# A change to a kernel

A Trainium2 kernel in raw Bass. Each change is traced through the code before it is run; then its result is given, and at the end why.

## The inputs

The reference program's inputs, by name, type and shape:

~~~text
x: float32 [32, 64, 128]
ctx_1024: float32 [32, 64, 128]
L0_xattn_W_Q: float32 [16, 128, 8]
L0_xattn_W_K: float32 [16, 128, 8]
L0_xattn_W_V: float32 [16, 128, 8]
L0_xattn_g_w: float32 [128, 128]
L0_xattn_g_b: float32 [128]
L0_xattn_out_w: float32 [128, 128]
L0_xattn_out_b: float32 [128]
L0_ffn_Wg: float32 [128, 8]
L0_ffn_bg: float32 [8]
L0_ffn_W1: float32 [8, 128, 512]
L0_ffn_b1: float32 [8, 512]
L0_ffn_W2: float32 [8, 512, 128]
L0_ffn_b2: float32 [8, 128]
~~~

## The kernel

This version passes the check below. Parts that the changes do not touch are left out, as marked.

~~~python
from contextlib import ExitStack
import numpy as np
import concourse.bass as bass
from concourse import mybir
F32 = mybir.dt.float32
BF16 = mybir.dt.bfloat16
F16 = mybir.dt.float16
I32 = mybir.dt.int32
ALU = mybir.AluOpType
ACT = mybir.ActivationFunctionType
AX = mybir.AxisListType
P = 128
BATCH, SEQ, D = 32, 64, 128
HEADS, HD = 16, 8
TOKENS = BATCH * SEQ
TILES = TOKENS // P
UNIT = 2 * P
UNITS = TOKENS // UNIT
PARTS = [(0, 4), (4, 8), (8, 12), (12, 14), (14, 16)]
EARLY_ROUTED = 12
PIECES = [0, UNIT, 2 * UNIT, 4 * UNIT, 6 * UNIT, 8 * UNIT]
PIECE_OF = [0, 1, 2, 2, 3, 3, 4, 4]
SWAPS = 3
UB = UNIT // SEQ
GROUPS = 4
GH = HEADS // GROUPS
Q = 32
QUARTER = TOKENS // 4
QT = TILES // 4
EXPERTS, HIDDEN = 8, 512
HC = HIDDEN // P
PAIRS = TILES + EXPERTS - 1
ROW = 2 * D + EXPERTS + 1
PACK = 2 * EXPERTS
EPS = 1e-5
STRIPS = 2
SW = GH * HD // STRIPS
CONST_PARTS = [("centre_all", P), ("rotary_k", 2 * SEQ), ("rotary_q", 2 * SEQ), ("head_in_group", GH), ("head_parity", STRIPS), ("eps", 1),
# ... lines 39 to 44 left out
CONST_WIDTH = _at
ROTARY_FROM = CONST_AT["rotary_k"][0]
CENTRE_FROM = CONST_AT["centre"][0]
EARLY_CONSTS = CONST_AT["head_mean"][0]
BEFORE_IDENT = CONST_AT["ident"][0]
ATTN_WEIGHTS = ["q", "q_pair_swapped", "k", "k_pair_swapped", "gate", "v_transposed", "out_plain"]
WIDE = D + EXPERTS
def build(nc, x, x_t, ctx, w_attn, w_out, g_b, out_b, w_gate, b_gate, w1, b1, w2, b2, consts, out):
    stack = ExitStack()
    with stack:
        def sb(name, shape, dt=F32):
            return stack.enter_context(nc.sbuf_tensor(name, shape, dt))
        def bank(name):
            return stack.enter_context(nc.psum_tensor(name, [P, 512], F32))[:, :]
        def sem(name):
            return stack.enter_context(nc.semaphore(name))
        token_rows = nc.dram_tensor("token_rows", [TOKENS, ROW], F32, kind="Internal").ap()
        cst = sb("cst", [P, BEFORE_IDENT])
        wat = sb("wat", [P, len(ATTN_WEIGHTS), P])
        wq_centred = sb("wq_centred", [P, 2, P])
        wgv_centred = sb("wgv_centred", [P, 2, P])
        to_x1 = sb("to_x1", [P, WIDE])
        out_wide = sb("out_wide", [P, WIDE])
# ... lines 68 to 72 left out
        router_w = sb("router_w", [P, EXPERTS])
# ... lines 74 to 85 left out
        q_parts = sb("q_parts", [P, 2, UNIT])
        k_parts = sb("k_parts", [P, 2, UNIT])
# ... lines 88 to 154 left out
        score_banks = stack.enter_context(nc.psum_tensor("score_banks", [P, GROUPS, 512], F32))
        product_banks = stack.enter_context(nc.psum_tensor("product_banks", [P, 2, 512], F32))
        bank_x, bank_y = bank("bank_x"), bank("bank_y")
# ... lines 158 to 162 left out
        y_banks = [product_banks[:, r, :] for r in range(2)]
        def const(name, *dims):
            at, width = CONST_AT[name]
            part = to_x1[:, 0:D] if name == "ident" else cst[:, at:at + width]
            if dims:
                part = part.rearrange("p (a b) -> p a b", a=dims[0])
            return part
# ... lines 170 to 177 left out
        warm_zeroed = sem("warm_zeroed")
        strips_zeroed, xb_done, late_xb_done = map(sem, ("strips_zeroed", "xb_done", "late_xb_done"))
        dve_step = sem("dve_step")
        floors_done = sem("floors_done")
        var_done, halves_set, var_eps_done, rstd_done = map(sem, ("var_done", "halves_set", "var_eps_done", "rstd_done"))
        wq_done, wq_copied, wgv_done, wgv_copied = map(sem, ("wq_done", "wq_copied", "wgv_done", "wgv_copied"))
        q_done, k_done, gv_done = map(sem, ("q_done", "k_done", "gv_done"))
        q_rotated, k_rotated, q_summed, k_summed = map(sem, ("q_rotated", "k_rotated", "q_summed", "k_summed"))
        qk_done, qk_copied, k_multiplied = map(sem, ("qk_done", "qk_copied", "k_multiplied"))
        qh_done, late_qh_done, values_copied, gv_copied = map(sem, ("qh_done", "late_qh_done", "values_copied", "gv_copied"))
        last_gate_projected, last_gate_copied = map(sem, ("last_gate_projected", "last_gate_copied"))
        gate_biased, gate_done = map(sem, ("gate_biased", "gate_done"))
        scores_done, sim_done, av_done = map(sem, ("scores_done", "sim_done", "av_done"))
        even_done, ret_done = map(sem, ("even_done", "ret_done"))
        squared, last_squared, hvar_done, hstd_done, hrstd_done = map(
            sem, ("squared", "last_squared", "hvar_done", "hstd_done", "hrstd_done"))
        gate_rstd_done, last_gate_rstd_done = map(sem, ("gate_rstd_done", "last_gate_rstd_done"))
        turned, attn_done, proj_done, x1_done = map(sem, ("turned", "attn_done", "proj_done", "x1_done"))
        var2_done, std2_done, rstd2_done, xn2_done = map(sem, ("var2_done", "std2_done", "rstd2_done", "xn2_done"))
        below_done, powers_done, weight_done = map(sem, ("below_done", "powers_done", "weight_done"))
        converted, chosen_done, ranks_done, tiles_done, lanes_done = map(
            sem, ("converted", "chosen_done", "ranks_done", "tiles_done", "lanes_done"))
        inverse_done, indices_done, pairs_known = map(sem, ("inverse_done", "indices_done", "pairs_known"))
        rows_out, weights_out = map(sem, ("rows_out", "weights_out"))
        got = [sem(f"got{t}") for t in range(TILES)]
# ... lines 203 to 206 left out
        START = 2
# ... lines 208 to 210 left out
        def _(sp):
            x_tiles = x.rearrange("(t p) d -> p t d", p=P)
            def load_x(c):
                sp.dma_start(x_all[:, QT * c:QT * c + QT, :], x_tiles[:, QT * c:QT * c + QT, :]).then_inc(x_in[c], 16)
            def load_xT(c):
                cols = slice(PIECES[c], PIECES[c + 1])
                sp.dma_start(xT[:, cols], x_t[:, cols]).then_inc(xT_in[c], 16)
            def load_ctx(c):
                cols = slice(PIECES[c], PIECES[c + 1])
                sp.dma_start(ctxT[:, cols], ctx[:, cols]).then_inc(ctx_in[c], 16)
            def swap_pairs(m):
                b = m % SWAPS
                sp.wait_ge(qk_copied, m - 1)
                for odd in range(2):
                    sp.dma_start(qk[b][odd:P:2, 1, :], qk[b][1 - odd:P:2, 0, :]).then_inc(swapped[b], 16)
            sp.dma_start(wat[:, 0:2, :], w_attn[:, 0:2, :]).then_inc(q_w_in, 16)
            load_ctx(0)
            load_xT(0)
            load_ctx(1)
            load_xT(1)
            sp.dma_start(wat[:, 4:7, :], w_attn[:, 4:7, :]).then_inc(late_w_in, 16)
            load_x(0)
            load_xT(2)
            load_ctx(2)
            load_x(1)
            load_xT(3)
            load_ctx(3)
            load_x(2)
            load_xT(4)
            load_ctx(4)
            load_x(3)
            sp.dma_start(gate_bias[:, :], g_b.partition_broadcast(P)).then_inc(gate_bias_in, 16)
            swap_pairs(2)
            sp.dma_start(out_bias[:, :], out_b).then_inc(out_bias_in, 16)
            sp.dma_start(router_bias[:, :], b_gate.partition_broadcast(P)).then_inc(bias_in, 16)
            sp.dma_start(router_w[:, :], w_gate).then_inc(bias_in, 16)
            sp.dma_start(out_wide[:, 0:D], w_out).then_inc(bias_in, 16)
            swap_pairs(3)
            sp.dma_start(cst[:, EARLY_CONSTS:BEFORE_IDENT], consts[:, EARLY_CONSTS:BEFORE_IDENT]).then_inc(late_consts_in, 16)
            sp.dma_start(to_x1[:, 0:D], consts[:, BEFORE_IDENT:CONST_WIDTH]).then_inc(late_consts_in, 16)
            part = EXPERTS * HIDDEN // 4
            for m in range(4, UNITS):
                swap_pairs(m)
                cols = slice(part * (m - 4), part * (m - 3))
                sp.dma_start(w1_all[:, cols], w1[:, cols]).then_inc(expert_w_in, 16)
                sp.dma_start(w2_all[:, cols], w2[:, cols]).then_inc(expert_w_in, 16)
            sp.dma_start(b1_all[:, :], b1).then_inc(expert_w_in, 16)
            sp.dma_start(b2_all[:, :], b2.partition_broadcast(P)).then_inc(expert_w_in, 16)
            row_tiles = token_rows.rearrange("(t p) r -> p t r", p=P)
            for g, (first, end) in enumerate(PARTS):
# ... lines 261 to 266 left out
        def _(pool):
# ... lines 268 to 272 left out
            def multiply_k(m):
                b = m % SWAPS
                pool.wait_ge(swapped[b], 32 * ((m - 2) // SWAPS + 1))
                pool.wait_ge(k_summed, m)
                pool.tensor_tensor(k_parts[:, :, :].rearrange("p s (b i) -> p s b i", b=UB),
                                   qk[b][:, :, UNIT:2 * UNIT].rearrange("p s (b i) -> p s b i", b=UB),
                                   const("rotary_k", 2).unsqueeze(2).broadcast_to([P, 2, UB, SEQ]), ALU.mult
                                   ).then_inc(k_multiplied, 1)
            def add_k(m):
                if m < 2:
                    pool.wait_ge(k_rotated, m + 1)
                else:
                    pool.wait_ge(k_multiplied, m - 1)
                    pool.wait_ge(scores_done, m - 1)
                pool.tensor_tensor(k_sum[m % 2][:, :], k_parts[:, 0, :], k_parts[:, 1, :], ALU.add).then_inc(k_summed, 1)
            def add_q(m):
                pool.wait_ge(q_rotated, m + 1)
                if m >= 2:
                    pool.wait_ge(qh_done, m - 1)
                pool.tensor_tensor(q_sum[m % 2][:, :], q_parts[:, 0, :], q_parts[:, 1, :], ALU.add).then_inc(q_summed, 1)
            def add_gate_bias(m):
                if m == 0:
                    pool.wait_ge(gate_bias_in, 16)
                if m < UNITS - 1:
                    pool.wait_ge(gv_copied, m + 1)
                else:
                    pool.wait_ge(last_gate_copied, 1)
                pool.tensor_tensor(gate[:, 2 * m:2 * m + 2, :], gate[:, 2 * m:2 * m + 2, :],
                                   gate_bias[:, :].unsqueeze(1).broadcast_to([P, 2, D]), ALU.add).then_inc(gate_biased, 1)
            def roots(c):
                tiles = slice(QT * c, QT * c + QT)
                pool.wait_ge(var_done, c + 1)
                pool.tensor_scalar(var_eps[:, tiles], mean_var[:, tiles, 1], EPS, None, ALU.add).then_inc(var_eps_done, 1)
                pool.wait_ge(var_eps_done, c + 1)
                pool.wait_ge(halves_set, 1)
                pool.tensor_tensor(rstd[:, tiles], var_eps[:, tiles], minus_half[:, :], ALU.pow).then_inc(rstd_done, 1)
            def add_out_bias(c):
                pool.wait_ge(xT_in[c + 1], 16)
                pool.wait_ge(out_bias_in, 16)
                cols = slice(QUARTER * c, QUARTER * c + QUARTER)
                pool.tensor_scalar(xT_plus_b[:, cols], xT[:, cols], out_bias[:, 0:1], None, ALU.add
                                   ).then_inc(late_xb_done, 1)
            def square(g):
                cols = slice(QUARTER * g, QUARTER * g + QUARTER)
                pool.wait_ge(ret_done, 2 * g + 2)
                pool.tensor_tensor(squares[:, cols], retT[:, cols], retT[:, cols], ALU.mult).then_inc(squared, 1)
            def scale_gate(g):
                first, end = PARTS[g]
                pool.wait_ge(hrstd_done, g + 1)
                pool.wait_ge(gate_done, end // 2)
                pool.tensor_tensor(gate_rstd[:, first:end, :].rearrange("p t (h d) -> p t h d", d=HD),
                                   gate[:, first:end, :].rearrange("p t (h d) -> p t h d", d=HD),
                                   head_rstd[:, first:end, :].unsqueeze(3).broadcast_to([P, end - first, HEADS, HD]),
                                   ALU.mult).then_inc(gate_rstd_done, 1)
            def normalise2(g):
                pool.wait_ge(rstd2_done, g + 1)
                for t in range(*PARTS[g]):
                    last = pool.tensor_scalar(rows[:, t, 0:D], rows[:, t, D:2 * D], rstd2[:, t:t + 1], shift2[:, t:t + 1],
                                              ALU.mult, ALU.add)
                last.then_inc(xn2_done, 1)
            add_k(0)
            add_q(0)
            add_k(1)
            add_q(1)
            roots(0)
            for m in range(UNITS - 2):
                multiply_k(m + 2)
                add_k(m + 2)
                add_q(m + 2)
                if m % 2 == 0:
                    roots(m // 2 + 1)
                if m == 0:
                    add_gate_bias(0)
                add_gate_bias(m + 1)
                if m in (3, 5):
                    square((m - 3) // 2)
            add_gate_bias(UNITS - 1)
            add_out_bias(2)
            square(2)
            add_out_bias(3)
            for g in range(4):
                scale_gate(g)
            for g in range(len(PARTS)):
                normalise2(g)
            last_row = pool.to_reg(TOKENS - 1)
            pool.wait_ge(indices_done, 1)
            pool.wait_ge(rows_out, 16 * len(PARTS))
            pool.wait_ge(weights_out, 16)
            for t in range(TILES):
# ... lines 362 to 372 left out
        def _(act):
            act.dma_start(cst[:, 0:ROTARY_FROM], consts[:, 0:ROTARY_FROM]).then_inc(centre_in, 16)
            act.dma_start(wat[:, 2:4, :], w_attn[:, 2:4, :]).then_inc(k_w_in, 16)
            act.dma_start(cst[:, ROTARY_FROM:CENTRE_FROM], consts[:, ROTARY_FROM:CENTRE_FROM]).then_inc(rotary_in, 16)
            act.dma_start(cst[:, CENTRE_FROM:EARLY_CONSTS], consts[:, CENTRE_FROM:EARLY_CONSTS]).then_inc(causal_in, 16)
            act.wait_ge(warm_zeroed, 1)
            nc.scalar.activation(unused[:, 0:1], warm[:, 0:1], ACT.Silu)
            head_mask = const("head_in_group")
            head_parity = const("head_parity")
            def split_q(m, planes):
                act.wait_ge(q_summed, m + 1)
                if m >= 2:
                    act.wait_ge(scores_done, m - 1)
                for g in planes:
                    last = nc.scalar.activation(q_heads[m % 2][:, g, :], q_sum[m % 2][:, :], ACT.Copy,
                                                scale=head_mask[:, g:g + 1])
                if GH - 1 in planes or m == 0:
                    last.then_inc(qh_done, 1)
            def copy_values(m):
                if m < 2:
                    act.wait_ge(strips_zeroed, 2)
                else:
                    act.wait_ge(av_done, 2 * (m - 1))
                act.wait_ge(gv_done, m + 1)
                into = strips[m % 2][:, :].rearrange("k (s w) -> k s w", s=STRIPS)[:, :, 0:UNIT]
                return nc.scalar.activation(
                    into.rearrange("k s (r f) -> k s r f", f=Q)[:, :, :, 0:SW],
                    bank_y[:, UNIT:2 * UNIT].rearrange("k (r s f) -> k s r f", s=STRIPS, f=SW), ACT.Copy
                    ).then_inc(values_copied, 1)
            def copy_gate(m, bank):
                act.wait_ge(rstd_done, m // 2 + 1)
                for j in range(2):
                    tile = 2 * m + j
                    last = nc.scalar.activation(gate[:, tile, :], bank[:, P * j:P * j + P], ACT.Copy,
                                                scale=rstd[:, tile:tile + 1])
                return last
            def close_gate(m):
                act.wait_ge(gate_biased, m + 1)
                nc.scalar.activation(gate[:, 2 * m:2 * m + 2, :], gate[:, 2 * m:2 * m + 2, :], ACT.Silu).then_inc(gate_done, 1)
            def copy_qk(m):
                act.wait_ge(qk_done, m - 1)
                if m - SWAPS >= 2:
                    act.wait_ge(k_multiplied, m - SWAPS - 1)
                    act.wait_ge(q_rotated, m - SWAPS + 1)
                nc.scalar.activation(qk[m % SWAPS][:, 0, :], bank_x, ACT.Copy).then_inc(qk_copied, 1)
            def even_heads(m):
                act.wait_ge(av_done, 2 * m + 2)
                if m >= 1:
                    act.wait_ge(ret_done, m)
                nc.scalar.activation(ret_sum[:, :].rearrange("p (b n) -> p b n", b=2), product_banks[:, :, 0:P],
                                     ACT.Copy, scale=head_parity[:, 0:1]).then_inc(even_done, 1)
            def square_unit(m):
                cols = slice(UNIT * m, UNIT * m + UNIT)
                act.wait_ge(ret_done, m + 1)
                nc.scalar.activation(squares[:, cols], retT[:, cols], ACT.Square).then_inc(last_squared, 1)
            def head_roots(g):
                act.wait_ge(hvar_done, max(g + 1, 2))
                act.wait_ge(floors_done, 1)
                for t in range(*PARTS[g]):
                    last = nc.scalar.activation(head_std[:, t, :], var_banks[g][:, HEADS * t:HEADS * t + HEADS], ACT.Sqrt,
                                                bias=head_eps[:, t:t + 1])
                last.then_inc(hstd_done, 1)
            def copy_x1(u):
                act.wait_ge(proj_done, u + 1)
                nc.scalar.activation(rows[:, 2 * u:2 * u + 2, D:2 * D + EXPERTS],
                                     x1_banks[u % 3].rearrange("p (j d) -> p j d", d=WIDE), ACT.Copy).then_inc(x1_done, 1)
            def roots2(g):
                first, end = PARTS[g]
                act.wait_ge(var2_done, g + 1)
                nc.scalar.activation(std2[:, first:end], mean_var2[:, first:end, 1], ACT.Sqrt, bias=const("eps")
                                     ).then_inc(std2_done, 1)
            act.wait_ge(wq_done, 1)
            nc.scalar.activation(wq_centred[:, :, :], score_banks[:, 1, 0:UNIT].rearrange("p (s f) -> p s f", s=2), ACT.Copy
                                 ).then_inc(wq_copied, 1)
            act.wait_ge(rotary_in, 16)
            split_q(0, range(GH // 2))
            act.wait_ge(wgv_done, 1)
            nc.scalar.activation(wgv_centred[:, :, :], bank_x[:, 0:UNIT].rearrange("p (s f) -> p s f", s=2), ACT.Copy
                                 ).then_inc(wgv_copied, 1)
            split_q(1, range(GH - 1))
            copy_values(0)
            copy_qk(2)
            split_q(1, range(GH - 1, GH))
            copy_gate(0, bank_y).then_inc(gv_copied, 1)
            for m in range(UNITS - 1):
                if m >= 1:
                    split_q(m + 1, range(GH // 2))
                    even_heads(m - 1)
                    split_q(m + 1, range(GH // 2, GH - 1))
                if m + 3 < UNITS:
                    copy_qk(m + 3)
                if m >= 1:
                    split_q(m + 1, range(GH - 1, GH))
                if m < UNITS - 2:
                    copy_values(m + 1)
                    copy_gate(m + 1, bank_y).then_inc(gv_copied, 1)
                else:
                    copy_values(m + 1)
                    nc.scalar.activation(out_wide[:, D:WIDE], bank_y[:, 0:EXPERTS], ACT.Copy).then_inc(gv_copied, 1)
                if m == UNITS - 3:
                    act.wait_ge(last_gate_projected, 1)
                    copy_gate(UNITS - 1, bank_x)
                    nc.scalar.activation(to_x1[:, D:WIDE], bank_x[:, UNIT:UNIT + EXPERTS], ACT.Copy
                                         ).then_inc(last_gate_copied, 1)
                close_gate(m)
            close_gate(UNITS - 1)
            nc.scalar.activation(unused[:, 1:2], warm[:, 0:1], ACT.Sqrt)
            head_roots(0)
            even_heads(UNITS - 2)
            head_roots(1)
            square_unit(UNITS - 2)
            head_roots(2)
            even_heads(UNITS - 1)
            square_unit(UNITS - 1)
            act.wait_ge(late_consts_in, 32)
            nc.scalar.activation(before_ones[:, 0, :], const("before"), ACT.Copy).then_inc(converted, 1)
            head_roots(3)
            head_roots(4)
# ... lines 491 to 497 left out
            roots2(2)
            nc.scalar.activation(before_ones[:, 1, :], const("ones"), ACT.Copy).then_inc(converted, 1)
            nc.scalar.activation(iota_h[:, :], const("iota"), ACT.Copy).then_inc(converted, 1)
            nc.scalar.activation(token_h[:, :], const("token_number"), ACT.Copy).then_inc(converted, 1)
            roots2(3)
            roots2(4)
# ... lines 504 to 520 left out
        def _(dve):
            steps = [0]
            def step(ins):
                steps[0] += 1
                ins.then_inc(dve_step, 1)
                return steps[0]
            def chain(ins):
                dve.wait_ge(dve_step, step(ins))
            nc.vector.memset(warm[:, :], 0.0).then_inc(warm_zeroed, 1)
            def statistics(first, end):
                c = first // QT
                dve.wait_ge(x_in[c], 16)
                for t in range(first, end):
                    last = nc.vector.bn_stats(stats[:, t, :], x_all[:, t, :])
                chain(last)
                for t in range(first, end):
                    last = nc.vector.bn_aggr(mean_var[:, t, :], stats[:, t, :])
                if end == QT * c + QT:
                    last.then_inc(var_done, 1)
            def head_floor():
                dve.wait_ge(var_done, 4)
                nc.vector.tensor_scalar(head_eps[:, :], mean_var[:, :, 1], EPS, EPS, ALU.add, ALU.mult).then_inc(floors_done, 1)
            def add_out_bias(first, end):
                cols = slice(UNIT * first, UNIT * end)
                dve.wait_ge(out_bias_in, 16)
                for c in range(3):
                    dve.wait_ge(xT_in[c], 16)
                nc.vector.tensor_scalar(xT_plus_b[:, cols], xT[:, cols], out_bias[:, 0:1], None, ALU.add).then_inc(xb_done, 1)
            rotary = [const(f"rotary_{x}", 2).unsqueeze(2).broadcast_to([P, 2, UB, SEQ]) for x in "qk"]
            head_mask = const("head_in_group")
            head_parity = const("head_parity")
            def rotate(parts, bank, table):
                return nc.vector.tensor_tensor(
                    parts[:, :, :].rearrange("p s (b i) -> p s b i", b=UB),
                    bank[:, :].rearrange("p (s b i) -> p s b i", s=2, b=UB), table, ALU.mult)
            def rotate_k(m):
                dve.wait_ge(k_done, m + 1)
                dve.wait_ge(k_summed, m)
                rotate(k_parts, (bank_x, product_banks[:, 0, :])[m], rotary[1]).then_inc(k_rotated, 1)
            def rotate_q(m):
                if m < 2:
                    dve.wait_ge(q_done, m + 1)
                dve.wait_ge(q_summed, m)
                if m < 2:
                    rotate(q_parts, (bank_y, product_banks[:, 1, :])[m], rotary[0]).then_inc(q_rotated, 1)
                else:
                    dve.wait_ge(swapped[m % SWAPS], 32 * ((m - 2) // SWAPS + 1))
                    nc.vector.tensor_tensor(q_parts[:, :, :].rearrange("p s (b i) -> p s b i", b=UB),
                                            qk[m % SWAPS][:, :, 0:UNIT].rearrange("p s (b i) -> p s b i", b=UB),
                                            rotary[0], ALU.mult).then_inc(q_rotated, 1)
            def mask_scores(m, j):
                dve.wait_ge(scores_done, m + 1)
                if m >= 1:
                    dve.wait_ge(av_done, 2 * (m - 1) + j + 1)
                nc.vector.tensor_tensor(
                    sim[j][:, :, :].rearrange("p r (g i) -> p r g i", i=SEQ),
                    score_banks[:, :, UNIT * j:UNIT * j + UNIT].rearrange("p r (g i) -> p r g i", i=SEQ),
                    const("causal").unsqueeze(1).unsqueeze(1).broadcast_to([P, GROUPS, GH, SEQ]), ALU.mult
                    ).then_inc(sim_done, 1)
            def odd_heads(m):
                dve.wait_ge(even_done, m + 1)
                nc.vector.scalar_tensor_tensor(
                    out=retT[:, m * UNIT:m * UNIT + UNIT].rearrange("p (b n) -> p b n", b=2),
                    in0=product_banks[:, :, P:2 * P], scalar=head_parity[:, 1:2],
                    in1=ret_sum[:, :].rearrange("p (b n) -> p b n", b=2), op0=ALU.mult, op1=ALU.add).then_inc(ret_done, 1)
            def late_planes():
                dve.wait_ge(q_summed, 1)
                for g in range(GH // 2, GH):
                    last = nc.vector.tensor_scalar(q_heads[0][:, g, :], q_sum[0][:, :], head_mask[:, g:g + 1], None, ALU.mult)
                last.then_inc(late_qh_done, 1)
            dve.wait_ge(rotary_in, 16)
            rotate_k(0)
            rotate_q(0)
            rotate_k(1)
            late_planes()
            rotate_q(1)
            statistics(0, QT)
            dve.wait_ge(causal_in, 16)
            for m in range(UNITS - 1):
                mask_scores(m, 0)
                if m == 1:
                    rotate_q(2)
                if m >= 1:
                    odd_heads(m - 1)
                mask_scores(m, 1)
                if m == 0:
                    statistics(QT, 2 * QT)
                if 1 <= m < UNITS - 2:
                    rotate_q(m + 2)
                if 1 <= m < 5:
                    statistics(2 * QT + 2 * (m - 1), 2 * QT + 2 * m)
            head_floor()
            add_out_bias(0, 2)
            add_out_bias(2, 4)
            def invert_heads(g):
                first, end = PARTS[g]
                dve.wait_ge(hstd_done, g + 1)
                nc.vector.reciprocal(head_rstd[:, first:end, :], head_std[:, first:end, :]).then_inc(hrstd_done, 1)
# ... lines 619 to 626 left out
            def close_attention(g):
                first, end = PARTS[g]
                cols = slice(P * first, P * end)
                dve.wait_ge(turned, g + 1)
                nc.vector.tensor_tensor(attn[:, cols], turn_banks[g % 2][:, 0:P * (end - first)], retT[:, cols], ALU.mult
                                        ).then_inc(attn_done, 1)
# ... lines 633 to 775 left out
            def load_pair(i):
                v = dve.value_load(pair[0:1, bass.ds(i, 1)], min_val=0, max_val=PACK * (TILES - 1) + EXPERTS)
                experts[i] = dve.snap(v & (EXPERTS - 1))
                tile = (v >> 4).with_bounds(max_val=TILES - 1)
                tiles_at[i] = dve.snap(tile * ROW)
                weights_at[i] = dve.snap(tile * ROW + (v & (PACK - 1)).with_bounds(max_val=EXPERTS))
            def fetch_w1(i, r):
                dve.wait_ge(hidden_done, START + i - 1)
                nc.vector.tensor_copy(w1_now[r][:, :], w1_all[:, bass.ds(experts[i] * HIDDEN, HIDDEN)]
                                      ).then_inc(w1_copied, 1)
            def copy_slotT(t):
                dve.wait_ge(slotT_done, t + 1)
                nc.vector.tensor_copy(slotT[:, P * t:P * t + P], slot_banks[t % 2][:, 0:P]).then_inc(slotT_copied, 1)
            def add_b2(i):
                dve.wait_ge(out_done, START + i)
                row = got_flat[:, bass.ds(tiles_at[i] + D, D)]
                nc.vector.scalar_tensor_tensor(out=row, in0=b2_all[:, bass.ds(experts[i] * D, D)],
                                               scalar=got_flat[:, bass.ds(weights_at[i] + 2 * D, 1)], in1=row,
                                               op0=ALU.mult, op1=ALU.add).then_inc(b2_added, 1)
# ... lines 795 to 817 left out
        def _(pe):
            mm = nc.tensor.matmul
            ident = const("ident")
            def keep_warm(n, where=bank_y):
                for _ in range(n):
                    mm(where, warm[:, 0:P], warm[:, :], start=True, stop=True)
            def project_q(m, where):
                pe.wait_ge(xT_in[PIECE_OF[m]], 16)
                for s in range(2):
                    last = mm(where[:, s * UNIT:s * UNIT + UNIT], wq_centred[:, s, :], xT[:, m * UNIT:m * UNIT + UNIT],
                              start=True, stop=True)
                last.then_inc(q_done, 1)
            def project_k(m, where):
                pe.wait_ge(ctx_in[PIECE_OF[m]], 16)
                for s in range(2):
                    last = mm(where[:, s * UNIT:s * UNIT + UNIT], wat[:, 2 + s, :], ctxT[:, m * UNIT:m * UNIT + UNIT],
                              start=True, stop=True)
                last.then_inc(k_done, 1)
            def project_qk(m):
                pe.wait_ge(xT_in[PIECE_OF[m]], 16)
                pe.wait_ge(ctx_in[PIECE_OF[m]], 16)
                if m == 2:
                    pe.wait_ge(wgv_copied, 1)
                else:
                    pe.wait_ge(qk_copied, m - 2)
                mm(bank_x[:, 0:UNIT], wq_centred[:, 0, :], xT[:, m * UNIT:m * UNIT + UNIT], start=True, stop=True)
                mm(bank_x[:, UNIT:2 * UNIT], wat[:, 2, :], ctxT[:, m * UNIT:m * UNIT + UNIT], start=True, stop=True
                   ).then_inc(qk_done, 1)
            def project_gate(m, where):
                pe.wait_ge(xT_in[PIECE_OF[m]], 16)
                for j in range(2):
                    tile = 2 * m + j
                    last = mm(where[:, P * j:P * j + P], xT[:, P * tile:P * tile + P], wgv_centred[:, 0, :],
                              start=True, stop=True)
                return last
            def project_values(m, where):
                pe.wait_ge(ctx_in[PIECE_OF[m]], 16)
                for j in range(2):
                    tile = 2 * m + j
                    last = mm(where[:, UNIT + P * j:UNIT + P * j + P], ctxT[:, P * tile:P * tile + P], wgv_centred[:, 1, :],
                              start=True, stop=True)
                return last
            def scores(m):
                pe.wait_ge(qh_done, m + 1)
                pe.wait_ge(k_summed, m + 1)
                if m == 0:
                    pe.wait_ge(late_qh_done, 1)
                else:
                    pe.wait_ge(sim_done, 2 * m)
                for j in range(2):
                    for b in range(2):
                        keys = slice(P * j + SEQ * b, P * j + SEQ * b + SEQ)
                        queries = slice(P * b + SEQ * j, P * b + SEQ * j + SEQ)
                        for r in range(GROUPS):
                            rows_of = slice(Q * r, Q * r + Q)
                            last = mm(score_banks[SEQ * b:SEQ * b + SEQ, r, UNIT * j:UNIT * j + UNIT],
                                      k_sum[m % 2][rows_of, keys], q_heads[m % 2][rows_of, :, queries],
                                      start=True, stop=True)
                last.then_inc(scores_done, 1)
            def products(m, j):
                if j == 0:
                    pe.wait_ge(values_copied, m + 1)
                    if m >= 1:
                        pe.wait_ge(ret_done, m)
                pe.wait_ge(sim_done, 2 * m + j + 1)
                heads = GH // STRIPS
                for s in range(STRIPS):
                    for r in range(GROUPS):
                        for b in range(2):
                            keys = slice(SEQ * b, SEQ * b + SEQ)
                            at = UNIT * s + P * j + Q * r
                            out_of = product_banks[Q * r:Q * r + Q, b, 0:heads * P].rearrange(
                                "p (g j i) -> p g j i", g=heads, j=2)[:, :, j, :]
                            last = mm(out_of, strips[m % 2][keys, at:at + Q],
                                      sim[j][keys, r, heads * SEQ * s:heads * SEQ * s + heads * SEQ],
                                      start=(s == 0), stop=(s == STRIPS - 1))
                last.then_inc(av_done, 1)
            def head_variances(g):
                if g < 3:
                    pe.wait_ge(squared, g + 1)
                else:
                    pe.wait_ge(last_squared, g - 2)
                if g == 4:
                    pe.wait_ge(hstd_done, g)
                if g == 0:
                    pe.wait_ge(last_gate_copied, 1)
                if g == 2:
                    pe.wait_ge(gv_copied, UNITS)
                for t in range(*PARTS[g]):
                    last = mm(var_banks[g][:, HEADS * t:HEADS * t + HEADS], squares[:, P * t:P * t + P], const("head_mean"),
                              start=True, stop=True)
                last.then_inc(hvar_done, 1)
            def turn(g):
                if g < 4:
                    pe.wait_ge(gate_rstd_done, g + 1)
                else:
                    pe.wait_ge(last_gate_rstd_done, 1)
                if g >= 2:
                    pe.wait_ge(attn_done, g - 1)
                if g < 2:
                    pe.wait_ge(hstd_done, g + 2)
                first, end = PARTS[g]
                for t in range(first, end):
                    at = P * (t - first)
                    last = nc.tensor.transpose(turn_banks[g % 2][:, at:at + P], gate_rstd[:, t, :], ident)
                last.then_inc(turned, 1)
            def start_x1(u):
                if u < 4:
                    pe.wait_ge(xb_done, u // 2 + 1)
                else:
                    pe.wait_ge(late_xb_done, u // 2 - 1)
                if u >= 3:
                    pe.wait_ge(x1_done, u - 2)
                for j in range(2):
                    tile = 2 * u + j
                    mm(x1_banks[u % 3][:, WIDE * j:WIDE * j + WIDE], xT_plus_b[:, P * tile:P * tile + P], to_x1[:, :],
                       start=(j == 0), stop=False)
            def project_out(u, g):
                pe.wait_ge(attn_done, g + 1)
                for j in range(2):
                    tile = 2 * u + j
                    last = mm(x1_banks[u % 3][:, WIDE * j:WIDE * j + WIDE], attn[:, P * tile:P * tile + P], out_wide[:, :],
                              start=False, stop=(j == 1))
                last.then_inc(proj_done, 1)
            pe.wait_ge(warm_zeroed, 1)
            keep_warm(7)
            pe.wait_ge(centre_in, 16)
            pe.wait_ge(q_w_in, 16)
            mm(score_banks[:, 1, 0:UNIT].rearrange("p (s f) -> p s f", s=2), const("centre_all"), wat[:, 0:2, :],
               start=True, stop=True).then_inc(wq_done, 1)
            keep_warm(1)
            pe.wait_ge(k_w_in, 16)
            project_k(0, bank_x)
            pe.wait_ge(wq_copied, 1)
            project_q(0, bank_y)
            project_k(1, product_banks[:, 0, :])
            project_q(1, product_banks[:, 1, :])
            pe.wait_ge(late_w_in, 16)
            pe.wait_ge(causal_in, 16)
            pe.wait_ge(k_rotated, 1)
            mm(bank_x[:, 0:P], const("centre_all"), wat[:, 4, :], start=True, stop=True)
            mm(bank_x[:, P:UNIT], wat[:, 5, :], const("centre"), start=True, stop=True).then_inc(wgv_done, 1)
            for m in range(UNITS):
                scores(m)
                if m == 0:
                    pe.wait_ge(wgv_copied, 1)
                    pe.wait_ge(q_rotated, 1)
                    project_gate(0, bank_y)
                    project_values(0, bank_y).then_inc(gv_done, 1)
                    project_qk(2)
                else:
                    products(m - 1, 1)
                if m + 3 < UNITS:
                    project_qk(m + 3)
                if m + 1 < UNITS:
                    pe.wait_ge(gv_copied, m + 1)
                    if m + 2 < UNITS:
                        project_gate(m + 1, bank_y)
                    else:
                        pe.wait_ge(last_gate_copied, 1)
                        mm(bank_y[:, 0:EXPERTS], wat[:, 6, :], to_x1[:, D:WIDE], start=True, stop=True)
                    project_values(m + 1, bank_y).then_inc(gv_done, 1)
                if m == UNITS - 3:
                    pe.wait_ge(qk_copied, UNITS - 2)
                    project_gate(UNITS - 1, bank_x)
                    pe.wait_ge(bias_in, 48)
                    pe.wait_ge(late_consts_in, 32)
                    mm(bank_x[:, UNIT:UNIT + EXPERTS], const("centre_all"), router_w[:, :], start=True, stop=True
                       ).then_inc(last_gate_projected, 1)
                products(m, 0)
                if m == UNITS - 2:
                    head_variances(0)
                    head_variances(1)
                if m == UNITS - 1:
                    head_variances(2)
            products(UNITS - 1, 1)
            pe.wait_ge(sim_done, 2 * UNITS)
            start_x1(0)
            start_x1(1)
            turn(0)
            head_variances(3)
            turn(1)
            head_variances(4)
            project_out(0, 0)
# ... lines 1002 to 1022 left out
            mm(hidden_banks[1][:, 0:P].rearrange("p (e t) -> p e t", e=EXPERTS), before_ones[:, 1, :],
               chosen[:, :, :].rearrange("p t e -> p e t"), start=True, stop=True).then_inc(ranks_done, 1)
            pe.wait_ge(tiles_done, 1)
            keep_warm(4)
# ... lines 1027 to 1036 left out
            def turn_rows(t):
                pe.wait_ge(got[t], 16)
                if t >= 2:
                    pe.wait_ge(slotT_copied, START + t - 1)
                nc.tensor.transpose(slot_banks[t % 2][:, 0:P], got_rows[:, t, 0:D], ident).then_inc(slotT_done, 1)
            experts, tiles_at = {}, {}
            def load_pair(i):
                v = pe.value_load(pair[0:1, bass.ds(i, 1)], min_val=0, max_val=PACK * (TILES - 1) + EXPERTS)
                experts[i] = pe.snap(v & (EXPERTS - 1))
                tiles_at[i] = pe.snap((v >> 4).with_bounds(max_val=TILES - 1) * P)
# ... lines 1047 to 1074 left out
def constants():
# ... lines 1076 to 1095 left out
    full = {
# ... lines 1097 to 1108 left out
        "iota": np.tile(p, (P, 1)),
        "token_number": P * np.arange(TILES)[None, :] + p[:, None],
        "expert_rank": np.tile(EXPERTS - np.arange(EXPERTS), (P, 1)),
# ... lines 1112 to 1117 left out
def kernel(x, ctx_1024, L0_xattn_W_Q, L0_xattn_W_K, L0_xattn_W_V, L0_xattn_g_w, L0_xattn_g_b, L0_xattn_out_w,
# ... lines 1119 to 1121 left out
    def per_head(w):
        return np.asarray(w).transpose(1, 0, 2).reshape(D, D)
# ... lines 1124 to 1145 left out
    for name, a in arrays.items():
        ins[f"in_{name}"] = np.ascontiguousarray(a)
        args.append(nc.dram_tensor(f"in_{name}", a.shape, mybir.dt.from_np(a.dtype), kind="ExternalInput").ap())
    out = nc.dram_tensor("out", (TOKENS, D), F32, kind="ExternalOutput").ap()
# ... lines 1150 to 1153 left out
~~~

## The check

Each version is built for the chip and then run in the instruction-level simulator with its race detector on. The run must end, and the outputs must be finite and agree with the reference within bounds. A version can fail by a data race, a semaphore race, a deadlock, NaN or inf, wrong values, a read of memory that it has not written, or a refusal by the build. The simulator fills memory that was never written with NaN and refuses most reads of bytes that still belong to an earlier tile.

## Change 1, to the kernel above

~~~diff
--- before.py
+++ after.py
@@ -185,7 +185,8 @@
         q_rotated, k_rotated, q_summed, k_summed = map(sem, ("q_rotated", "k_rotated", "q_summed", "k_summed"))
         qk_done, qk_copied, k_multiplied = map(sem, ("qk_done", "qk_copied", "k_multiplied"))
         qh_done, late_qh_done, values_copied, gv_copied = map(sem, ("qh_done", "late_qh_done", "values_copied", "gv_copied"))
-        last_gate_projected, last_gate_copied = map(sem, ("last_gate_projected", "last_gate_copied"))
+        w_route_done, w_route_copied, out_route_done, out_route_copied = map(
+            sem, ("w_route_done", "w_route_copied", "out_route_done", "out_route_copied"))
         gate_biased, gate_done = map(sem, ("gate_biased", "gate_done"))
         scores_done, sim_done, av_done = map(sem, ("scores_done", "sim_done", "av_done"))
         even_done, ret_done = map(sem, ("even_done", "ret_done"))
@@ -229,9 +230,9 @@
             load_ctx(1)
             load_xT(1)
             sp.dma_start(wat[:, 4:7, :], w_attn[:, 4:7, :]).then_inc(late_w_in, 16)
-            load_x(0)
             load_xT(2)
             load_ctx(2)
+            load_x(0)
             load_x(1)
             load_xT(3)
             load_ctx(3)
@@ -248,10 +249,11 @@
             swap_pairs(3)
             sp.dma_start(cst[:, EARLY_CONSTS:BEFORE_IDENT], consts[:, EARLY_CONSTS:BEFORE_IDENT]).then_inc(late_consts_in, 16)
             sp.dma_start(to_x1[:, 0:D], consts[:, BEFORE_IDENT:CONST_WIDTH]).then_inc(late_consts_in, 16)
-            part = EXPERTS * HIDDEN // 4
             for m in range(4, UNITS):
                 swap_pairs(m)
-                cols = slice(part * (m - 4), part * (m - 3))
+            part = EXPERTS * HIDDEN // 4
+            for c in range(4):
+                cols = slice(part * c, part * c + part)
                 sp.dma_start(w1_all[:, cols], w1[:, cols]).then_inc(expert_w_in, 16)
                 sp.dma_start(w2_all[:, cols], w2[:, cols]).then_inc(expert_w_in, 16)
             sp.dma_start(b1_all[:, :], b1).then_inc(expert_w_in, 16)
@@ -293,10 +295,7 @@
             def add_gate_bias(m):
                 if m == 0:
                     pool.wait_ge(gate_bias_in, 16)
-                if m < UNITS - 1:
-                    pool.wait_ge(gv_copied, m + 1)
-                else:
-                    pool.wait_ge(last_gate_copied, 1)
+                pool.wait_ge(gv_copied, m + 1)
                 pool.tensor_tensor(gate[:, 2 * m:2 * m + 2, :], gate[:, 2 * m:2 * m + 2, :],
                                    gate_bias[:, :].unsqueeze(1).broadcast_to([P, 2, D]), ALU.add).then_inc(gate_biased, 1)
             def roots(c):
@@ -336,22 +335,24 @@
             add_q(1)
             roots(0)
             for m in range(UNITS - 2):
+                if m >= 1:
+                    add_gate_bias(m - 1)
+                if m in (1, 3, 5):
+                    roots((m + 1) // 2)
                 multiply_k(m + 2)
+                add_q(m + 2)
                 add_k(m + 2)
-                add_q(m + 2)
-                if m % 2 == 0:
-                    roots(m // 2 + 1)
-                if m == 0:
-                    add_gate_bias(0)
-                add_gate_bias(m + 1)
-                if m in (3, 5):
-                    square((m - 3) // 2)
+            for m in range(UNITS - 3, UNITS - 1):
+                add_gate_bias(m)
+            square(0)
+            square(1)
             add_gate_bias(UNITS - 1)
+            square(2)
             add_out_bias(2)
-            square(2)
-            add_out_bias(3)
             for g in range(4):
                 scale_gate(g)
+                if g == 0:
+                    add_out_bias(3)
             for g in range(len(PARTS)):
                 normalise2(g)
             last_row = pool.to_reg(TOKENS - 1)
@@ -388,7 +389,7 @@
                                                 scale=head_mask[:, g:g + 1])
                 if GH - 1 in planes or m == 0:
                     last.then_inc(qh_done, 1)
-            def copy_values(m):
+            def copy_values(m, bank):
                 if m < 2:
                     act.wait_ge(strips_zeroed, 2)
                 else:
@@ -397,7 +398,7 @@
                 into = strips[m % 2][:, :].rearrange("k (s w) -> k s w", s=STRIPS)[:, :, 0:UNIT]
                 return nc.scalar.activation(
                     into.rearrange("k s (r f) -> k s r f", f=Q)[:, :, :, 0:SW],
-                    bank_y[:, UNIT:2 * UNIT].rearrange("k (r s f) -> k s r f", s=STRIPS, f=SW), ACT.Copy
+                    bank[:, UNIT:2 * UNIT].rearrange("k (r s f) -> k s r f", s=STRIPS, f=SW), ACT.Copy
                     ).then_inc(values_copied, 1)
             def copy_gate(m, bank):
                 act.wait_ge(rstd_done, m // 2 + 1)
@@ -447,38 +448,47 @@
             act.wait_ge(rotary_in, 16)
             split_q(0, range(GH // 2))
             act.wait_ge(wgv_done, 1)
-            nc.scalar.activation(wgv_centred[:, :, :], bank_x[:, 0:UNIT].rearrange("p (s f) -> p s f", s=2), ACT.Copy
+            nc.scalar.activation(wgv_centred[:, :, :], bank_y[:, 0:UNIT].rearrange("p (s f) -> p s f", s=2), ACT.Copy
                                  ).then_inc(wgv_copied, 1)
+            copy_qk(2)
             split_q(1, range(GH - 1))
-            copy_values(0)
-            copy_qk(2)
+            copy_values(0, bank_y)
             split_q(1, range(GH - 1, GH))
+            copy_qk(3)
             copy_gate(0, bank_y).then_inc(gv_copied, 1)
-            for m in range(UNITS - 1):
-                if m >= 1:
-                    split_q(m + 1, range(GH // 2))
-                    even_heads(m - 1)
-                    split_q(m + 1, range(GH // 2, GH - 1))
+            for m in range(1, UNITS - 1):
+                split_q(m + 1, range(GH // 2))
+                if m == UNITS - 3:
+                    act.wait_ge(w_route_done, 1)
+                    act.wait_ge(av_done, 2 * m)
+                    nc.scalar.activation(to_x1[:, D:WIDE], product_banks[:, 0, UNIT:UNIT + EXPERTS], ACT.Copy
+                                         ).then_inc(w_route_copied, 1)
+                if m == UNITS - 2:
+                    act.wait_ge(out_route_done, 1)
+                    act.wait_ge(av_done, 2 * m)
+                    nc.scalar.activation(out_wide[:, D:WIDE], product_banks[:, 0, UNIT:UNIT + EXPERTS], ACT.Copy
+                                         ).then_inc(out_route_copied, 1)
+                even_heads(m - 1)
+                if m <= UNITS - 3:
+                    copy_values(m, bank_y)
+                else:
+                    copy_values(UNITS - 1, bank_y)
+                split_q(m + 1, range(GH // 2, GH))
                 if m + 3 < UNITS:
                     copy_qk(m + 3)
-                if m >= 1:
-                    split_q(m + 1, range(GH - 1, GH))
-                if m < UNITS - 2:
-                    copy_values(m + 1)
-                    copy_gate(m + 1, bank_y).then_inc(gv_copied, 1)
+                if m <= UNITS - 3:
+                    copy_gate(m, bank_y).then_inc(gv_copied, 1)
                 else:
-                    copy_values(m + 1)
-                    nc.scalar.activation(out_wide[:, D:WIDE], bank_y[:, 0:EXPERTS], ACT.Copy).then_inc(gv_copied, 1)
+                    copy_gate(UNITS - 1, bank_y).then_inc(gv_copied, 1)
                 if m == UNITS - 3:
-                    act.wait_ge(last_gate_projected, 1)
-                    copy_gate(UNITS - 1, bank_x)
-                    nc.scalar.activation(to_x1[:, D:WIDE], bank_x[:, UNIT:UNIT + EXPERTS], ACT.Copy
-                                         ).then_inc(last_gate_copied, 1)
-                close_gate(m)
+                    copy_values(UNITS - 2, bank_x)
+                    copy_gate(UNITS - 2, bank_x).then_inc(gv_copied, 1)
+                close_gate(m - 1)
+            close_gate(UNITS - 2)
+            even_heads(UNITS - 2)
             close_gate(UNITS - 1)
             nc.scalar.activation(unused[:, 1:2], warm[:, 0:1], ACT.Sqrt)
             head_roots(0)
-            even_heads(UNITS - 2)
             head_roots(1)
             square_unit(UNITS - 2)
             head_roots(2)
@@ -556,13 +566,13 @@
             def rotate_k(m):
                 dve.wait_ge(k_done, m + 1)
                 dve.wait_ge(k_summed, m)
-                rotate(k_parts, (bank_x, product_banks[:, 0, :])[m], rotary[1]).then_inc(k_rotated, 1)
+                rotate(k_parts, (bank_y, product_banks[:, 0, :])[m], rotary[1]).then_inc(k_rotated, 1)
             def rotate_q(m):
                 if m < 2:
                     dve.wait_ge(q_done, m + 1)
                 dve.wait_ge(q_summed, m)
                 if m < 2:
-                    rotate(q_parts, (bank_y, product_banks[:, 1, :])[m], rotary[0]).then_inc(q_rotated, 1)
+                    rotate(q_parts, (bank_x, product_banks[:, 1, :])[m], rotary[0]).then_inc(q_rotated, 1)
                 else:
                     dve.wait_ge(swapped[m % SWAPS], 32 * ((m - 2) // SWAPS + 1))
                     nc.vector.tensor_tensor(q_parts[:, :, :].rearrange("p s (b i) -> p s b i", b=UB),
@@ -598,14 +608,12 @@
             dve.wait_ge(causal_in, 16)
             for m in range(UNITS - 1):
                 mask_scores(m, 0)
-                if m == 1:
-                    rotate_q(2)
                 if m >= 1:
                     odd_heads(m - 1)
                 mask_scores(m, 1)
                 if m == 0:
                     statistics(QT, 2 * QT)
-                if 1 <= m < UNITS - 2:
+                if m < UNITS - 2:
                     rotate_q(m + 2)
                 if 1 <= m < 5:
                     statistics(2 * QT + 2 * (m - 1), 2 * QT + 2 * m)
@@ -837,7 +845,7 @@
                 pe.wait_ge(xT_in[PIECE_OF[m]], 16)
                 pe.wait_ge(ctx_in[PIECE_OF[m]], 16)
                 if m == 2:
-                    pe.wait_ge(wgv_copied, 1)
+                    pe.wait_ge(q_rotated, 1)
                 else:
                     pe.wait_ge(qk_copied, m - 2)
                 mm(bank_x[:, 0:UNIT], wq_centred[:, 0, :], xT[:, m * UNIT:m * UNIT + UNIT], start=True, stop=True)
@@ -900,7 +908,7 @@
                 if g == 4:
                     pe.wait_ge(hstd_done, g)
                 if g == 0:
-                    pe.wait_ge(last_gate_copied, 1)
+                    pe.wait_ge(gv_copied, UNITS - 1)
                 if g == 2:
                     pe.wait_ge(gv_copied, UNITS)
                 for t in range(*PARTS[g]):
@@ -947,51 +955,57 @@
                start=True, stop=True).then_inc(wq_done, 1)
             keep_warm(1)
             pe.wait_ge(k_w_in, 16)
-            project_k(0, bank_x)
+            project_k(0, bank_y)
             pe.wait_ge(wq_copied, 1)
-            project_q(0, bank_y)
+            project_q(0, bank_x)
             project_k(1, product_banks[:, 0, :])
             project_q(1, product_banks[:, 1, :])
             pe.wait_ge(late_w_in, 16)
             pe.wait_ge(causal_in, 16)
             pe.wait_ge(k_rotated, 1)
-            mm(bank_x[:, 0:P], const("centre_all"), wat[:, 4, :], start=True, stop=True)
-            mm(bank_x[:, P:UNIT], wat[:, 5, :], const("centre"), start=True, stop=True).then_inc(wgv_done, 1)
+            mm(bank_y[:, 0:P], const("centre_all"), wat[:, 4, :], start=True, stop=True)
+            mm(bank_y[:, P:UNIT], wat[:, 5, :], const("centre"), start=True, stop=True).then_inc(wgv_done, 1)
+            def project_gv(m, bank):
+                project_gate(m, bank)
+                project_values(m, bank).then_inc(gv_done, 1)
+            project_qk(2)
             for m in range(UNITS):
                 scores(m)
                 if m == 0:
                     pe.wait_ge(wgv_copied, 1)
-                    pe.wait_ge(q_rotated, 1)
-                    project_gate(0, bank_y)
-                    project_values(0, bank_y).then_inc(gv_done, 1)
-                    project_qk(2)
                 else:
                     products(m - 1, 1)
+                if m < UNITS - 2:
+                    pe.wait_ge(gv_copied, m)
+                    project_gv(m, bank_y)
                 if m + 3 < UNITS:
                     project_qk(m + 3)
-                if m + 1 < UNITS:
-                    pe.wait_ge(gv_copied, m + 1)
-                    if m + 2 < UNITS:
-                        project_gate(m + 1, bank_y)
-                    else:
-                        pe.wait_ge(last_gate_copied, 1)
-                        mm(bank_y[:, 0:EXPERTS], wat[:, 6, :], to_x1[:, D:WIDE], start=True, stop=True)
-                    project_values(m + 1, bank_y).then_inc(gv_done, 1)
                 if m == UNITS - 3:
                     pe.wait_ge(qk_copied, UNITS - 2)
-                    project_gate(UNITS - 1, bank_x)
+                    project_gv(UNITS - 2, bank_x)
+                if m == UNITS - 2:
+                    pe.wait_ge(gv_copied, UNITS - 2)
+                    project_gv(UNITS - 1, bank_y)
+                if m == UNITS - 4:
+                    pe.wait_ge(ret_done, m)
                     pe.wait_ge(bias_in, 48)
                     pe.wait_ge(late_consts_in, 32)
-                    mm(bank_x[:, UNIT:UNIT + EXPERTS], const("centre_all"), router_w[:, :], start=True, stop=True
-                       ).then_inc(last_gate_projected, 1)
-                products(m, 0)
-                if m == UNITS - 2:
+                    mm(product_banks[:, 0, UNIT:UNIT + EXPERTS], const("centre_all"), router_w[:, :], start=True, stop=True
+                       ).then_inc(w_route_done, 1)
+                if m == UNITS - 3:
+                    pe.wait_ge(ret_done, m)
+                    pe.wait_ge(w_route_copied, 1)
+                    mm(product_banks[:, 0, UNIT:UNIT + EXPERTS], wat[:, 6, :], to_x1[:, D:WIDE], start=True, stop=True
+                       ).then_inc(out_route_done, 1)
+                if m == UNITS - 1:
                     head_variances(0)
                     head_variances(1)
+                products(m, 0)
                 if m == UNITS - 1:
                     head_variances(2)
             products(UNITS - 1, 1)
             pe.wait_ge(sim_done, 2 * UNITS)
+            pe.wait_ge(out_route_copied, 1)
             start_x1(0)
             start_x1(1)
             turn(0)
~~~

### Trace

1. The hunks in order:
- Semaphores: `last_gate_projected`/`last_gate_copied` go; four `*_route_*` arrive, net +2.
- SP: `load_x(0)` moves after `load_ctx(2)`; expert weight loads move after all `swap_pairs`.
- Pool: one rule for `add_gate_bias`; new loop order; `square`, `roots`, `add_out_bias` moved.
- ACT: `copy_values` takes a bank; wgv is read from `bank_y`; `copy_qk(2)` and `copy_qk(3)` come early; gate copies lag by one unit; route copies read `product_banks[:, 0, 256:264]`; `even_heads(6)` is earlier.
- DVE: unit 0's k and q banks are swapped; `rotate_q(2)` is at m=0.
- PE: same bank swap, `project_qk(2)` before the loop, `project_gv`, route matmuls, `head_variances(0)`/`(1)` at m=7.

2. Early banks. PE writes k0 into `bank_y` and q0 into `bank_x` after `wq_copied`. DVE reads `bank_y` in `rotate_k(0)` after `k_done` 1, and PE writes wgv there only after `pe.wait_ge(k_rotated, 1)`. ACT reads it after `wgv_done`. The next write, `project_gv(0, bank_y)`, follows `pe.wait_ge(wgv_copied, 1)`. `bank_x` is read by `rotate_q(0)`; `project_qk(2)` now waits `q_rotated` 1. Both handovers are ordered.

3. Does `bank_x` stay ordered afterwards? `project_qk(3)` waits `qk_copied` 1, `project_qk(4)` waits 2, `project_qk(7)` waits 5. Six copies (units 2 to 7) end with `copy_qk(7)` at ACT m=4. `project_gv(6, bank_x)` waits `qk_copied` 6. No gap shows.

4. `bank_y`: `project_gv(m)` waits `gv_copied` m. At m=1 that is 1, from `copy_gate(0)`, which follows `copy_values(0)` on ACT. The Trainium skill's PSUM page calls ScalarE's queue strict FIFO, and PE has also waited `values_copied` 1 in `products(0, 0)`. At m=5 the wait is 5. Unit 7 waits 6, and the sixth increment is `copy_gate(5)`. ACT's increments run 0..4, then 5 and 6 at m=5, then 7 at m=6: eight, so `gv_copied, UNITS` can be met.

5. `head_variances(0)` now waits `gv_copied` 7. The `var_banks` definition is not printed; the old waits (`last_gate_copied` for g=0, `gv_copied` 8 for g=2) fit `bank_x` for g=0 and 1, `bank_y` for g=2. The seventh increment follows both ACT reads of unit 6 in `bank_x`, and the eighth follows unit 7's reads of `bank_y`. The new thresholds match that use.

6. Values and strips. `copy_values(5)` waits `av_done` 8 and `gv_done` 6; `copy_values(6, bank_x)` waits 10 and 7; `copy_values(7)` waits 12 and 8. PE issues gv 5, 6, 7 in that order. `strips[0]` was last read by `products(4, 1)`, av 10; `strips[1]` by `products(5, 1)`, av 12. Neither strip is overwritten early.

7. First route matmul, PE m=4: `ret_done` 4 means ACT and DVE have finished unit 3's product banks. It writes columns 256..263 of bank 0. Does `products(4, 0)` destroy them? Its outputs use `0:heads*P` = 0..255, and `start` clears bits over the bank, not data, as the Trainium skill's PSUM page states. The values survive. No accumulation is open at the route matmul, since `products(3, 1)` ended with s=1.

8. Could ACT's read collide with PE? ACT m=5 waits `w_route_done` 1 and `av_done` 10. PE's tenth increment is `products(4, 1)`; its next product-bank write sits behind `ret_done` 5 and `w_route_copied` 1. DVE's `odd_heads(4)` needs `even_done` 5, later on ACT. All three engines are kept apart on that bank.

9. Second route matmul, PE m=5: reads `wat[:, 6]` (`late_w_in` waited) and `to_x1[:, D:WIDE]` (after `w_route_copied`). ACT m=6 reads after `out_route_done` and `av_done` 12. PE next writes in `products(6, 0)` after `ret_done` 6, which needs `even_done` 6, issued on ACT after that read. The `out_wide` copy is covered by `pe.wait_ge(out_route_copied, 1)` before any `project_out`. `bias_in` 48 and `late_consts_in` 32 are all the increments on those semaphores, and cover `router_w`, `out_wide[:, 0:D]`, the identity and `head_mean`.

10. Deadlock at start: `project_qk(2)` needs xT and ctx piece 2 and `q_rotated` 1, none of them behind scores. ACT `copy_qk(2)` takes `qk_done` 1; `split_q(1)` takes `q_summed` 2; `copy_values(0)` takes `gv_done` 1, after `scores(0)` with `qh_done` 1 from `split_q(0)`. ACT `copy_qk(3)` needs `qk_done` 2, issued by PE before `products(0, 0)` with `qk_copied` 1. `copy_gate(0)` needs `rstd_done` 1 from `roots(0)`, before the Pool loop. DVE `rotate_q(2)` needs `swapped[2]` 32 (`qk_copied` 1) and `q_summed` 2. The start-up drains.

11. Middle, m=3. Pool: `add_gate_bias(2)` needs `gv_copied` 3 (ACT m=2), `roots(2)` needs `var_done` 3 (DVE m=2), `add_q(5)` needs `q_rotated` 6 (DVE m=3) and `qh_done` 4. ACT m=3: `split_q(4)` needs `q_summed` 5 (Pool m=2), `copy_gate(3)` needs `rstd_done` 2 (Pool m=1), `close_gate(2)` needs `gate_biased` 3 (Pool m=3's start). DVE `rotate_q(5)` needs `q_summed` 5 and `swapped[2]` 64, from `copy_qk(5)` at ACT m=2. Every edge points backward or to an earlier place in the same trip.

12. Swapping `add_q` and `add_k`: `add_q(2)` overwrites `q_sum[0]` after `qh_done` 1; DVE's reads in `late_planes` precede `q_rotated` 3. `add_k(2)` keeps `scores_done` 1. `copy_qk(7)` waits `k_multiplied` 3 and `q_rotated` 5, both available. Operand reuse is unchanged.

13. Last trips. ACT m=5: `copy_gate(6)` needs `rstd_done` 4 from Pool m=5, itself behind `gv_copied` 5 and `var_done` 4 (DVE m=4). PE m=7: `head_variances(0)`/`(1)` need `squared` 1 and 2; Pool reaches them after `add_gate_bias(6)`, needing `gv_copied` 7, with `ret_done` 2 and 4. ACT `even_heads(6)` needs av 14, before those matmuls, and `ret_done` 6. `close_gate(7)` needs `gate_biased` 8. `square(2)` needs `ret_done` 6. None waits on a later PE instruction.

14. The tail of DVE (unit 7 masks, `odd_heads(6)`, `scale_last_gate`) is left out. Up to `head_roots(0)`/`(1)` ACT needs only printed DVE work (`floors_done`, `ret_done` 6), and `even_heads(6)` moved earlier, so a tail that worked before is not given a new cycle by the printed lines. Pool's `add_out_bias(3)` after `scale_gate(0)` feeds only `start_x1(6)` and later. Its region, columns 1536..2047, needs `xT_in[4]`, which it waits for.

15. SP: `expert_w_in` still gets the same ten increments, only later; `swap_pairs(7)` needs `qk_copied` 6. `load_x(0)` uses its own `x_in[0]`. No SP wait precedes data that it needs.

16. No fault followed from the printed lines. The riskiest new access is ACT's read of the route columns in product bank 0, closed by `act.wait_ge(av_done, 2 * m)` with PE's `w_route_copied` and, for the second, the `even_done`/`ret_done` chain. The forecast is a pass, with residual doubt in the unseen DVE tail.

Verdict before the run: it passes the check (chance of passing: 88 in 100).

### Result

The version passed the check. It also gave the right result on a Trainium2 chip.

## Why change 1 passed

A near version failed with a data race:

~~~text
PsumBankConflict: PSUM bank conflict (core 0): Activation READ(product_banks) and the earlier PE WRITE(product_banks) both use PSUM bank 4, partitions 0-31, and nothing orders them: the earlier instruction is PE instruction #301 and engine Activation is only synchronized with PE instructions through #260.
Prior Instruction I-3422 :  PE Matmult out=[dt.float32@product_banks_set+64:[[1024, 32], [128, 2], [1, 64]]] in=[dt.float32@sim1_set+128:[[1024, 64], [1, 128]], dt.float32@strips0_set+384:[[544, 64], [1, 32]]] start_tensor_calc=False stop_tensor_calc=True tile_size=(64, 32) tile_position=(0, 0) 
[cut]
~~~

From that version to this one:

~~~diff
--- before.py
+++ after.py
@@ -461,8 +461,10 @@
                 if m == UNITS - 3:
                     act.wait_ge(w_route_done, 1)
+                    act.wait_ge(av_done, 2 * m)
                     nc.scalar.activation(to_x1[:, D:WIDE], product_banks[:, 0, UNIT:UNIT + EXPERTS], ACT.Copy
                                          ).then_inc(w_route_copied, 1)
                 if m == UNITS - 2:
                     act.wait_ge(out_route_done, 1)
+                    act.wait_ge(av_done, 2 * m)
                     nc.scalar.activation(out_wide[:, D:WIDE], product_banks[:, 0, UNIT:UNIT + EXPERTS], ACT.Copy
                                          ).then_inc(out_route_copied, 1)
~~~

The easiest place to break is the first route copy. On PE the route matmul with `w_route_done` is issued at m=4, followed by `products(4, 0)` and, after `scores(5)`, by `products(4, 1)`. Both write bank 0 of `product_banks`, the bank ACT reads at columns 256 to 263. `w_route_done` 1 covers the route matmul, but neither of these later products. `act.wait_ge(av_done, 2 * m)`, which is 10 at m=5, also waits for the end of `products(4, 1)`. PE's next write there is held by `pe.wait_ge(w_route_copied, 1)`. For the out route the same wait is 12, and `products(6, 0)` waits for `ret_done` 6, which needs a later `even_heads(5)` on ACT.

The near version lacked both `av_done` waits. Its message shows a PE write from `sim1` and `strips0` with stop set, hence `products(4, 1)`; the ACT read is likely the first route copy, since the message does not print it. It names partitions 0-31. The read's columns are disjoint from that write's. The PSUM page of the Trainium skill gives the deciding rule: two engines in one bank and quadrant collide whatever the address. The message applies it by bank and partitions.

The trace in hindsight. The forecast was right. Step 8 decided it: it took `av_done` 10 as the count that puts ACT's read behind `products(4, 1)`, and the near version without that wait fails against exactly such a write. Step 9 did the same for the second copy with 12. The recounted thresholds hold: six `copy_qk` increments, eight `gv_copied` increments, `swapped[2]` 64 and `bias_in` 48. Step 5 inferred `var_banks` from old waits, and step 14 rested on the left-out DVE tail; the pass settles both for the checker, and the correct chip result is a separate observation.

To carry over. When a small matmul result is parked in spare columns of a PSUM bank that PE keeps using, check that the reader waits for every later PE write to that bank already issued, not only the matmul that made the result, and that PE's next write waits for the reader.
